# A change to a kernel

A Trainium2 kernel in Tile. Each change is traced through the code before it is run; then its result is given, and at the end why.

## The inputs

The reference program's inputs, by name, type and shape:

~~~text
x: float32 [64, 64, 512]
cond_1024: float32 [64, 256]
L0_cond_W3: float32 [256, 512]
L0_cond_b3: float32 [512]
L0_cond_W2: float32 [512, 512]
L0_cond_b2: float32 [512]
L0_ffn_W_base: float32 [512, 512]
L0_ffn_b_base: float32 [512]
L0_ffn_A_s: float32 [512, 16]
L0_ffn_B_s: float32 [16, 512]
L0_ffn_A_r: float32 [6, 512, 16]
L0_ffn_B_r: float32 [6, 16, 512]
L0_ffn_W_router: float32 [512, 6]
L0_ffn_b_router: float32 [6]
~~~

## The kernel

This version passes the check below.

~~~python
from contextlib import ExitStack
import concourse.bass as bass
import concourse.tile as tile
from concourse import mybir
from concourse.bass import ts
from concourse.masks import make_identity
from concourse._compat import with_exitstack
F32 = mybir.dt.float32
AF = mybir.ActivationFunctionType
ALU = mybir.AluOpType
AX = mybir.AxisListType
PSUM = bass.MemoryType.PSUM
P = 128
B, N, D, Q = 64, 64, 512, 256
E, R, TOP_K = 6, 16, 2
T = B * N
TB = 512
NB = T // (2 * TB)
BB = 2 * TB // N
NH = N // 2
NS = TB // P
NC = D // P
KH = NC // 2
DH = D // 2
NQ = Q // P
G = E + 1
GR = G * R
HC = GR + E
@with_exitstack
def adaln_ffn(ctx: ExitStack, tc: tile.TileContext, xa, x0, x1, head, w3, w2, wb, a, bcat, br, outT):
    nc = tc.nc
    const = ctx.enter_context(tc.tile_pool(name="const", bufs=1))
    xpool = ctx.enter_context(tc.tile_pool(name="x", bufs=3))
    vpool = ctx.enter_context(tc.tile_pool(name="v", bufs=2))
    mid = ctx.enter_context(tc.tile_pool(name="mid", bufs=1))
    tmp = ctx.enter_context(tc.tile_pool(name="tmp", bufs=2))
    tmp1 = ctx.enter_context(tc.tile_pool(name="tmp1", bufs=1))
    small = ctx.enter_context(tc.tile_pool(name="small", bufs=1))
    ps_p = ctx.enter_context(tc.tile_pool(name="ps_p", bufs=6, space=PSUM))
    ps_h = ctx.enter_context(tc.tile_pool(name="ps_h", bufs=1, space=PSUM))
    outTv = outT.rearrange("k c h p t -> p c k h t")
    xs, vs, ss = {}, {}, {}
    def load_x(k):
        xs[k] = xpool.tile([P, NC, 2, TB], F32, tag="x", name=f"x_{k}")
        for c in range(NC):
            nc.sync.dma_start(xs[k][:, c].rearrange("p h t -> p (h t)"), x1[k - 1, c])
    def first_rows(c):
        return xs[0][:, c].rearrange("p (g h n) -> p g h n", g=2 if c else 4, h=2)
    def rows(k, f, h):
        return first_rows(f)[:, :, h] if k == 0 else split(xs[k][:, f, h])
    def split(t, g=2):
        return t.rearrange("p (g n) -> p g n", g=g)
    def loaded(src, shape, name):
        t = const.tile(shape, F32, tag=name, name=name)
        nc.sync.dma_start(t, src)
        return t
    def load_weight(src, name):
        t = const.tile([P, NC, D], F32, tag=name, name=name)
        for c in range(NC):
            nc.sync.dma_start(t[:, c, :], src[ts(c, P), :])
        return t
    NH0 = NQ * B + 3 * NC
    head_sb = const.tile([P, NH0 + NQ * P], F32, tag="head_sb", name="head_sb")
    cond_sb = head_sb[:, : NQ * B].rearrange("p (c b) -> p c b", c=NQ)
    b3_sb, b2_sb, bb_sb = (head_sb[:, NQ * B + n * NC : NQ * B + (n + 1) * NC] for n in range(3))
    w3_sb = const.tile([P, NC - 1, NQ, P], F32, tag="w3_sb", name="w3_sb")
    w3_of = [head_sb[:, NH0:].rearrange("p (c f) -> p c f", c=NQ)] + [w3_sb[:, f] for f in range(NC - 1)]
    w2_sb = const.tile([P, NC, D], F32, tag="w2_sb", name="w2_sb")
    xs[0] = xpool.tile([P, NC, 2 * TB], F32, tag="x", name="x_0")
    ones = nc.const_aps.tensor(1.0, (P, TB), mybir.dt.bfloat16)
    scratch = const.tile([P, 1], F32, tag="scratch", name="scratch")
    def load_x0(c, g):
        nc.sync.dma_start(xs[0][:, c, ts(g, TB)], x0[2 * c + g - 1])
    def load_xa(n):
        nc.sync.dma_start(xs[0][:, 0, ts(n, TB // 2)], xa[n])
    def load_w2(c):
        nc.sync.dma_start(w2_sb[:, c, :], w2[ts(c, P), :])
    nc.sync.dma_start(head_sb, head)
    nc.scalar.activation(scratch, ones[:, :1], AF.Relu)
    load_xa(0)
    load_w2(0)
    load_xa(1)
    nc.sync.dma_start(w3_sb, w3)
    for c in range(1, NC):
        load_x0(c, 0)
        load_w2(c)
        load_x0(c - 1, 1)
    load_x0(NC - 1, 1)
    a_sb = loaded(a, [P, NC, HC], "a_sb")
    br_sb = loaded(br.partition_broadcast(P), [P, E], "br_sb")
    wb_sb = load_weight(wb, "wb_sb")
    bcat_sb = loaded(bcat, [GR, D], "bcat_sb")
    load_x(1)
    load_x(2)
    ident = const.tile([P, P], F32, tag="ident", name="ident")
    make_identity(nc, ident)
    tri = const.tile([P, E, E], F32, tag="tri", name="tri")
    nc.gpsimd.memset(tri, 0.0)
    for e in range(1, E):
        nc.gpsimd.memset(tri[:, e, :e], 1.0)
    def weight_sums(w, name):
        b11, b12 = w[:, :KH, :DH], w[:, :KH, DH:]
        b21, b22 = w[:, KH:, :DH], w[:, KH:, DH:]
        t = [const.tile([P, KH, DH], F32, tag=f"{name}_{i}", name=f"{name}_{i}") for i in range(4)]
        steps = [
            lambda: nc.vector.tensor_tensor(t[0], b12, b11, ALU.subtract),
            lambda: nc.vector.tensor_tensor(t[1], b22, t[0], ALU.subtract),
            lambda: nc.vector.tensor_tensor(t[2], b22, b12, ALU.subtract),
            lambda: nc.vector.tensor_tensor(t[3], b21, t[1], ALU.subtract),
        ]
        return {1: b11, 2: b21, 3: b22, 4: t[3], 5: t[0], 6: t[1], 7: t[2]}, steps
    def product(ps, i, j, w, s, start=True):
        for c in range(KH):
            nc.tensor.matmul(
                ps, w[i][:, c, ts(j, P)], s[i][:, c, :], start=start and c == 0, stop=c == KH - 1,
                skip_group_check=True,
            )
    q_sb = const.tile([P, NC, B], F32, tag="q_sb", name="q_sb")
    def idle(n):
        p = ps_p.tile([P, TB], F32, tag="pp", name="idle")
        for _ in range(n):
            nc.tensor.matmul(p, ones[:, :P], ones, start=True, stop=True)
    def embed(fs, name):
        pq = ps_h.tile([P, len(fs), B], F32, tag="ph", name=name)
        for n, f in enumerate(fs):
            for c in range(NQ):
                nc.tensor.matmul(
                    pq[:, n], w3_of[f][:, c], cond_sb[:, c, :], start=(c == 0), stop=(c == NQ - 1)
                )
        for n, f in enumerate(fs):
            nc.scalar.activation(q_sb[:, f, :], pq[:, n], AF.Relu, bias=b3_sb[:, f : f + 1])
    def modulate(k):
        vs[k] = v = vpool.tile([P, NC, 2, TB], F32, tag="v", name=f"v_{k}")
        vsum = small.tile([P, NC, BB], F32, tag="vsum", name=f"vsum_{k}")
        nq = small.tile([P, NC, BB], F32, tag="nq", name=f"nq_{k}")
        def sums(c):
            xc = xs[k][:, c].rearrange("p h (b n) -> p b h n", n=NH)
            q = q_sb[:, c, ts(k, BB)]
            nc.vector.tensor_scalar(nq[:, c], q, float(N), None, ALU.mult)
            nc.vector.tensor_reduce(vsum[:, c, :], xc, AX.XY, ALU.add)
            nc.vector.tensor_tensor(vsum[:, c, :], vsum[:, c, :], q, ALU.mult)
        def batches(c, lo, hi):
            for b in range(lo, hi):
                nc.scalar.activation(
                    v[:, c, :, ts(b, NH)], xs[k][:, c, :, ts(b, NH)], AF.Identity,
                    bias=vsum[:, c, b : b + 1], scale=nq[:, c, b : b + 1],
                )
        n = BB // 4
        parts = [(c, lo) for c in range(NC) for lo in range(0, BB, n)]
        steps = [lambda: sums(0)]
        for m, (c, lo) in enumerate(parts):
            if lo == 0 and c + 1 < NC:
                steps.append(lambda c=c, lo=lo: (sums(c + 1), batches(c, lo, lo + n)))
            else:
                steps.append(lambda c=c, lo=lo: batches(c, lo, lo + n))
        return steps
    def batches_of(c, lo, hi):
        x = first_rows(c)
        n = BB // x.shape[1]
        x = x[:, lo // n, :, lo % n * NH : (lo % n + hi - lo) * NH]
        return x.rearrange("p h (b n) -> p h b n", n=NH)
    def batch_sums(vsum, c, lo, hi):
        n = min(hi - lo, BB // first_rows(c).shape[1])
        for b in range(lo, hi, n):
            xc = batches_of(c, b, b + n).rearrange("p h b n -> p b h n")
            nc.vector.tensor_reduce(vsum[:, c, b : b + n], xc, AX.XY, ALU.add)
    def modulate_group(v, vsum, c, lo, hi):
        nb = hi - lo
        batch_sums(vsum, c, lo, hi)
        xc = batches_of(c, lo, hi)
        vc = v[:, c, :, lo * NH : hi * NH].rearrange("p h (b n) -> p h b n", n=NH)
        sc = vsum[:, c, lo:hi]
        for h in range(2):
            nc.vector.scalar_tensor_tensor(
                vc[:, h], xc[:, h], float(N), sc.unsqueeze(2).to_broadcast([P, nb, NH]), ALU.mult, ALU.add
            )
        q = q_sb[:, c, lo:hi].unsqueeze(1).unsqueeze(3).to_broadcast([P, 2, nb, NH])
        nc.vector.tensor_tensor(vc, vc, q, ALU.mult)
    def modulate_scalar(v, vsum, nq, c, lo, hi):
        batch_sums(vsum, c, lo, hi)
        nc.vector.tensor_scalar(nq[:, c, lo:hi], q_sb[:, c, lo:hi], float(N), None, ALU.mult)
        nc.vector.tensor_tensor(vsum[:, c, lo:hi], vsum[:, c, lo:hi], q_sb[:, c, lo:hi], ALU.mult)
        for b in range(lo, hi):
            nc.scalar.activation(
                v[:, c, :, ts(b, NH)], batches_of(c, b, b + 1)[:, :, 0], AF.Identity,
                bias=vsum[:, c, b : b + 1], scale=nq[:, c, b : b + 1],
            )
    def row_sums(a, name, cols=slice(0, TB)):
        a11, a12, a21, a22 = a[:, :KH, 0, cols], a[:, KH:, 0, cols], a[:, :KH, 1, cols], a[:, KH:, 1, cols]
        s = [mid.tile([P, KH, TB], F32, tag=f"{name}{i}", name=f"{name}{i}")[:, :, cols] for i in range(4)]
        steps = [
            lambda: nc.vector.tensor_tensor(s[0], a21, a22, ALU.add),
            lambda: nc.vector.tensor_tensor(s[1], s[0], a11, ALU.subtract),
            lambda: nc.vector.tensor_tensor(s[2], a11, a21, ALU.subtract),
            lambda: nc.vector.tensor_tensor(s[3], a12, s[1], ALU.subtract),
        ]
        return {1: a11, 2: a12, 3: s[3], 4: a22, 5: s[0], 6: s[1], 7: s[2]}, steps
    behind = []
    def fill(n):
        for _ in range(min(n, len(behind))):
            behind.pop(0)()
    def prepare(k):
        behind.extend(modulate(k))
        ss[k], steps = row_sums(vs[k], "s")
        behind.extend(steps)
    def relu(y, f, h, src, cols=slice(0, TB)):
        nc.scalar.activation(y[:, f, h, cols], src, AF.Relu, bias=b2_sb[:, f : f + 1])
    def first_mixed(y):
        vs[0] = v = vpool.tile([P, NC, 2, TB], F32, tag="v", name="v_0")
        vsum = small.tile([P, NC, BB], F32, tag="vsum", name="vsum_0")
        nq = small.tile([P, NC, BB], F32, tag="nq", name="nq_0")
        half, cols = BB // 2, BB // 2 * NH
        other = slice(cols, TB)
        s, s_steps = row_sums(v, "s", other)
        def part(p, c, f, lo, hi):
            nc.tensor.matmul(
                p[:, :, lo * NH : hi * NH], w2_sb[:, c, ts(f, P)], v[:, c, :, lo * NH : hi * NH],
                start=(c == 0 and lo == 0), stop=(c == NC - 1), skip_group_check=True,
            )
        def without_sums(c):
            for j in range(KH):
                nc.tensor.matmul(
                    px[j], w2_sb[:, c, ts(j, P)], v[:, c, 0, other], start=(c == 0), stop=(c % KH == KH - 1),
                    skip_group_check=True,
                )
            if c == KH - 1:
                for j in range(KH):
                    nc.scalar.copy(p1[j], px[j])
        idle(8)
        embed([0], "pq0")
        idle(2)
        p0 = [ps_p.tile([P, 2, cols], F32, tag="pp", name=f"py_{f}") for f in range(NC)]
        px = [ps_p.tile([P, cols], F32, tag="pp", name=f"yx_0_{j}") for j in range(KH)]
        p1 = [mid.tile([P, cols], F32, tag=f"p1_{j}", name=f"p1_0_{j}") for j in range(KH)]
        for c in range(NC):
            pieces = ((0, half // 2), (half // 2, half)) if c == 0 else ((0, half),)
            for lo, hi in pieces:
                modulate_group(v, vsum, c, lo, hi)
                for f in range(NC):
                    part(p0[f], c, f, lo, hi)
                if c == 0 and lo == 0:
                    embed(range(1, NC), "pq")
            if c > 0:
                modulate_scalar(v, vsum, nq, c - 1, half, BB)
            if c == NC - 1:
                modulate_scalar(v, vsum, nq, c, half, BB)
            if c > 1:
                without_sums(c - 2)
        for f in range(NC):
            nc.scalar.activation(y[:, f, :, :cols], p0[f], AF.Relu, bias=b2_sb[:, f : f + 1])
        for c in range(NC - 2, NC):
            without_sums(c)
        for step in t2_steps + s_steps:
            step()
        behind.extend(tb_steps)
        prepare(1)
        fill(1)
        for j in range(KH):
            relu(y, j, 0, px[j], other)
        for j in range(KH):
            f1, f2 = j, KH + j
            bank = lambda n: ps_p.tile([P, cols], F32, tag="pp", name=f"y{n}_0_{j}")
            temp = lambda n: tmp.tile([P, TB], F32, tag=n, name=f"{n}_0_{j}")[:, :cols]
            py, pw, pz = bank("y"), bank("w"), bank("z")
            u, r, r1, r2 = temp("u"), temp("u22"), temp("u21"), temp("u12")
            product(py, 6, j, t2, s)
            nc.vector.tensor_tensor(u, py, p1[j], ALU.add)
            product(pw, 5, j, t2, s)
            nc.vector.tensor_tensor(r, pw, u, ALU.add)
            product(pz, 7, j, t2, s)
            nc.vector.tensor_tensor(r, pz, r, ALU.add)
            relu(y, f2, 1, r, other)
            fill(1)
            product(pw, 3, j, t2, s, start=False)
            nc.vector.tensor_tensor(r2, pw, u, ALU.add)
            relu(y, f2, 0, r2, other)
            fill(1)
            product(pz, 4, j, t2, s, start=False)
            nc.vector.tensor_tensor(r1, pz, u, ALU.add)
            relu(y, f1, 1, r1, other)
            fill(1)
    def first_seven(k, y):
        s = ss[k]
        if k + 1 < NB:
            prepare(k + 1)
        for j in range(KH):
            f1, f2 = j, KH + j
            bank = lambda n: ps_p.tile([P, TB], F32, tag="pp", name=f"y{n}_{k}_{j}")
            temp = lambda n, pool=tmp: pool.tile([P, TB], F32, tag=n, name=f"{n}_{k}_{j}")
            px, py, pw, pz = bank("x"), bank("y"), bank("w"), bank("z")
            p1, u, r, r1, r2 = temp("p1", tmp1), temp("u"), temp("u22"), temp("u21"), temp("u12")
            product(px, 1, j, t2, s)
            nc.scalar.copy(p1, px)
            product(py, 6, j, t2, s)
            nc.vector.tensor_tensor(u, py, p1, ALU.add)
            fill(1)
            product(pw, 5, j, t2, s)
            nc.vector.tensor_tensor(r, pw, u, ALU.add)
            fill(1)
            product(pz, 7, j, t2, s)
            nc.vector.tensor_tensor(r, pz, r, ALU.add)
            relu(y, f2, 1, r)
            fill(2)
            product(px, 2, j, t2, s, start=False)
            relu(y, f1, 0, px)
            product(pw, 3, j, t2, s, start=False)
            nc.vector.tensor_tensor(r2, pw, u, ALU.add)
            relu(y, f2, 0, r2)
            fill(1)
            product(pz, 4, j, t2, s, start=False)
            nc.vector.tensor_tensor(r1, pz, u, ALU.add)
            relu(y, f1, 1, r1)
            fill(1)
    w = const.tile([P, 2 * NS, G], F32, tag="w", name="w")
    nc.gpsimd.memset(w[:, :, 0:1], 1.0)
    def gate(k, ph):
        shape = [P, 2 * NS, E]
        lg = small.tile(shape, F32, tag="lg", name=f"lg_{k}")
        nc.vector.tensor_tensor(
            lg, ph[:, :, GR:HC], br_sb.unsqueeze(1).to_broadcast(shape), ALU.add
        )
        mx = small.tile([P, 2 * NS], F32, tag="mx", name=f"mx_{k}")
        nc.vector.tensor_reduce(mx, lg, AX.X, ALU.max)
        nc.vector.tensor_tensor(lg, lg, mx.unsqueeze(2).to_broadcast(shape), ALU.subtract)
        g = small.tile(shape, F32, tag="g", name=f"g_{k}")
        nc.scalar.activation(g, lg, AF.Exp)
        sm = small.tile([P, 2 * NS], F32, tag="sm", name=f"sm_{k}")
        nc.vector.tensor_reduce(sm, g, AX.X, ALU.add)
        rs = small.tile([P, 2 * NS], F32, tag="rs", name=f"rs_{k}")
        nc.vector.reciprocal(rs, sm)
        nc.vector.tensor_tensor(g, g, rs.unsqueeze(2).to_broadcast(shape), ALU.mult)
        pair = [P, 2 * NS, E, E]
        gj = g.unsqueeze(2).to_broadcast(pair)
        ge = g.unsqueeze(3).to_broadcast(pair)
        gt = small.tile(pair, F32, tag="gt", name=f"gt_{k}")
        eq = small.tile(pair, F32, tag="eq", name=f"eq_{k}")
        nc.vector.tensor_tensor(eq, gj, ge, ALU.is_equal)
        nc.vector.tensor_tensor(gt, gj, ge, ALU.is_gt)
        nc.vector.tensor_tensor(eq, eq, tri.unsqueeze(1).to_broadcast(pair), ALU.mult)
        nc.vector.tensor_tensor(gt, gt, eq, ALU.add)
        rank = small.tile(shape, F32, tag="rank", name=f"rank_{k}")
        nc.vector.tensor_reduce(rank, gt, AX.X, ALU.add)
        nc.vector.scalar_tensor_tensor(w[:, :, 1:G], rank, float(TOP_K), g, ALU.is_lt, ALU.mult)
    def second(k, y, ph):
        sy = sys_[k]
        ps, p1s, us, us22, us21, us12 = {}, {}, {}, {}, {}, {}
        def prod(i, j, name, start=True):
            if start:
                ps[name, j] = ps_p.tile([P, TB], F32, tag="pp", name=f"o{name}_{k}_{j}")
            product(ps[name, j], i, j, tb, sy, start=start)
        def temp(n, j, pool=tmp):
            return pool.tile([P, TB], F32, tag=n, name=f"o{n}_{k}_{j}")
        def copy_p1(j):
            p1s[j] = temp("p1", j, tmp1)
            nc.scalar.copy(p1s[j], ps["x", j])
        def add_u(j):
            us[j] = temp("u", j)
            nc.vector.tensor_tensor(us[j], ps["y", j], p1s[j], ALU.add)
            us22[j], us21[j], us12[j] = temp("u22", j), temp("u21", j), temp("u12", j)
            for t, f, h in ((us22, KH + j, 1), (us21, j, 1), (us12, KH + j, 0)):
                x = rows(k, f, h)
                nc.gpsimd.tensor_tensor(split(t[j], x.shape[1]), split(us[j], x.shape[1]), x, ALU.add)
        def add_r(j):
            nc.vector.tensor_tensor(us22[j], ps["z", j], us22[j], ALU.add)
        def routed(name, j, f, hw):
            nc.tensor.matmul(
                ps[name, j], bcat_sb[:, ts(f, P)], hw, start=False, stop=True, skip_group_check=True
            )
        def finish(f, h, p, add):
            g = add.shape[1]
            nc.vector.scalar_tensor_tensor(add, split(p, g), bb_sb[:, f : f + 1], add, ALU.add, ALU.add)
            nc.sync.dma_start(split(outTv[:, f, k, h], g), add)
        def part(p, cols, i, start):
            for c in range(KH):
                nc.tensor.matmul(
                    p[:, cols], tb[i][:, c, ts(1, P)], sy[i][:, c, cols], start=start and c == 0, stop=False,
                    skip_group_check=True,
                )
        def last_routed(p, cols, hw):
            nc.tensor.matmul(
                p[:, cols], bcat_sb[:, ts(KH + 1, P)], hw[:GR, cols], start=False, stop=True,
                skip_group_check=True,
            )
        def leave(p, cols, h, add, queue):
            f = KH + 1
            nc.vector.scalar_tensor_tensor(
                add[:, cols], p[:, cols], bb_sb[:, f : f + 1], add[:, cols], ALU.add, ALU.add
            )
            queue.dma_start(outTv[:, f, k, h, cols], add[:, cols])
        left = [9]
        def share():
            fill(-(-len(behind) // left[0]))
            left[0] -= 1
        gate(k, ph)
        prod(1, 0, "x")
        copy_p1(0)
        prod(6, 0, "y")
        add_u(0)
        hw = small.tile([P, 2 * NS, GR], F32, tag="hw", name=f"hw_{k}")
        nc.vector.tensor_tensor(
            hw.rearrange("p s (g r) -> p s g r", r=R),
            ph[:, :, :GR].rearrange("p s (g r) -> p s g r", r=R),
            w.unsqueeze(3).to_broadcast([P, 2 * NS, G, R]),
            ALU.mult,
        )
        share()
        prod(7, 0, "z")
        prod(2, 0, "x", start=False)
        add_r(0)
        prod(1, 1, "x")
        copy_p1(1)
        share()
        prod(4, 0, "z", start=False)
        prod(6, 1, "y")
        add_u(1)
        share()
        prod(7, 1, "z")
        pt = ps_h.tile([P, 2 * NS, P], F32, tag="ph", name=f"pt_{k}")
        hwT = small.tile([P, 2, TB], F32, tag="hwT", name=f"hwT_{k}")
        for s in range(2 * NS):
            nc.tensor.transpose(pt[:GR, s, :], hw[:, s, :], ident)
        for h in range(2):
            nc.scalar.copy(hwT[:GR, h], pt[:GR, ts(h, NS)].rearrange("p s t -> p (s t)"))
        hwd = small.tile([P, TB], F32, tag="hwd", name=f"hwd_{k}")
        nc.gpsimd.tensor_tensor(hwd[:GR], hwT[:GR, 0], hwT[:GR, 1], ALU.subtract)
        prod(5, 0, "w")
        add_r(1)
        share()
        routed("x", 0, 0, hwT[:GR, 0])
        finish(0, 0, ps["x", 0], rows(k, 0, 0))
        routed("z", 0, 0, hwT[:GR, 1])
        finish(0, 1, ps["z", 0], split(us21[0]))
        routed("w", 0, KH, hwT[:GR, 1])
        finish(KH, 1, ps["w", 0], split(us22[0]))
        share()
        if k < NB - 1:
            prod(5, 1, "w")
            routed("w", 1, KH + 1, hwT[:GR, 1])
            finish(KH + 1, 1, ps["w", 1], split(us22[1]))
        else:
            last = [(ps_p.tile([P, TB], F32, tag="pp", name=f"last_{lo}"), slice(lo, hi), queue)
                    for lo, hi, queue in ((0, 3 * P, nc.sync), (3 * P, TB, nc.scalar))]
            for p, cols, queue in last:
                part(p, cols, 5, True)
                last_routed(p, cols, hwT[:, 1])
                leave(p, cols, 1, us22[1], queue)
        share()
        prod(2, 1, "x", start=False)
        routed("x", 1, 1, hwT[:GR, 0])
        finish(1, 0, ps["x", 1], rows(k, 1, 0))
        share()
        prod(4, 1, "z", start=False)
        routed("z", 1, 1, hwT[:GR, 1])
        finish(1, 1, ps["z", 1], split(us21[1]))
        share()
        prod(3, 0, "w", start=False)
        routed("w", 0, KH, hwd[:GR])
        finish(KH, 0, ps["w", 0], split(us12[0]))
        share()
        if k < NB - 1:
            prod(3, 1, "w", start=False)
            routed("w", 1, KH + 1, hwd[:GR])
            finish(KH + 1, 0, ps["w", 1], split(us12[1]))
            return
        for p, cols, queue in last:
            part(p, cols, 3, False)
            last_routed(p, cols, hwd)
            leave(p, cols, 0, us12[1], queue)
    sys_ = {}
    t2, t2_steps = weight_sums(w2_sb, "t2")
    tb, tb_steps = weight_sums(wb_sb, "tb")
    for k in range(NB):
        y = mid.tile([P, NC, 2, TB], F32, tag="y", name=f"y_{k}")
        if k == 0:
            first_mixed(y)
        else:
            first_seven(k, y)
        ph = ps_h.tile([P, 2 * NS, P], F32, tag="ph", name=f"ph_{k}")
        for h, s in ((0, 0), (0, 1), (1, 0), (1, 1), (0, 2), (0, 3), (1, 2), (1, 3)):
            for c in range(NC):
                nc.tensor.matmul(
                    ph[:, h * NS + s, :HC], y[:, c, h, ts(s, P)], a_sb[:, c, :],
                    start=(c == 0), stop=(c == NC - 1),
                )
        sys_[k], steps = row_sums(y, "sy")
        for step in steps:
            step()
        if k == 0:
            fill(4)
        second(k, y, ph)
        if k + 3 < NB:
            load_x(k + 3)
def kernel(**inputs):
    import numpy as np
    import concourse.bacc as bacc
    from concourse.bass_utils import run_bass_kernel_spmd
    i = {n: np.asarray(v) for n, v in inputs.items()}
    chunked = lambda b: b.reshape(NC, P).T
    a = np.concatenate(
        [i["L0_ffn_A_s"], i["L0_ffn_A_r"].transpose(1, 0, 2).reshape(D, E * R), i["L0_ffn_W_router"]], axis=1
    )
    w3 = i["L0_cond_W3"].reshape(NQ, P, NC, P).transpose(1, 2, 0, 3)
    grouped = lambda g: i["x"][:BB].reshape(g, BB // g, 2, NH, D).transpose(4, 0, 2, 1, 3).reshape(NC, P, 2 * TB)
    xa = grouped(4)[0, :, :TB].reshape(P, 2, TB // 2).transpose(1, 0, 2)
    first = np.concatenate([grouped(4)[:1], grouped(2)[1:]])
    rest = i["x"][BB:].reshape(NB - 1, BB, 2, NH, D).transpose(4, 0, 2, 1, 3).reshape(D, -1)
    host = {
        "xa": xa,
        "x0": first.reshape(NC, P, 2, TB).transpose(0, 2, 1, 3).reshape(2 * NC, P, TB)[1:],
        "x1": rest.reshape(NC, P, NB - 1, 2 * TB).transpose(2, 0, 1, 3),
        "head": np.concatenate(
            [i["cond_1024"].T.reshape(NQ, P, B).transpose(1, 0, 2).reshape(P, NQ * B)]
            + [chunked(i[n]) for n in ("L0_cond_b3", "L0_cond_b2", "L0_ffn_b_base")]
            + [w3[:, 0].reshape(P, NQ * P)], axis=1
        ),
        "w3": w3[:, 1:],
        "w2": i["L0_cond_W2"],
        "wb": i["L0_ffn_W_base"],
        "a": a.reshape(NC, P, HC).transpose(1, 0, 2),
        "bcat": np.concatenate([i["L0_ffn_B_s"], i["L0_ffn_B_r"].reshape(E * R, D)], axis=0),
        "br": i["L0_ffn_b_router"],
    }
    nc = bacc.Bacc("TRN2", target_bir_lowering=False, num_devices=1)
    arrays, args = {}, []
    for name, v in host.items():
        v = np.ascontiguousarray(v)
        arrays[f"in_{name}_dram"] = v
        args.append(
            nc.dram_tensor(f"in_{name}_dram", v.shape, mybir.dt.from_np(v.dtype), kind="ExternalInput").ap()
        )
    args.append(nc.dram_tensor("out_dram", (NB, NC, 2, P, TB), F32, kind="ExternalOutput").ap())
    with tile.TileContext(nc) as tc, tc.manual_schedule():
        adaln_ffn(tc, *args)
    r = run_bass_kernel_spmd(nc, [arrays], core_ids=[0])
    out = r.results[0]["out_dram"].reshape(NB, NC, 2, P, BB, NH).transpose(0, 4, 2, 5, 1, 3)
    return np.ascontiguousarray(out).reshape(B, N, D)
~~~

## The check

Each version is built for the chip and then run in the instruction-level simulator with its race detector on. The run must end, and the outputs must be finite and agree with the reference within bounds. A version can fail by a data race, a semaphore race, a deadlock, NaN or inf, wrong values, a read of memory that it has not written, or a refusal by the build. The simulator fills memory that was never written with NaN and refuses most reads of bytes that still belong to an earlier tile. Tile gives a tile its slot at its first write; tiles of one tag take their slots in the order in which the code first writes them, while other ready work may be reordered; a deadlock over slots is found when the kernel is built.

## Change 1, to the kernel above

~~~diff
--- before.py
+++ after.py
@@ -33,7 +33,7 @@
     xpool = ctx.enter_context(tc.tile_pool(name="x", bufs=3))
     vpool = ctx.enter_context(tc.tile_pool(name="v", bufs=2))
     mid = ctx.enter_context(tc.tile_pool(name="mid", bufs=1))
-    tmp = ctx.enter_context(tc.tile_pool(name="tmp", bufs=2))
+    tmp = ctx.enter_context(tc.tile_pool(name="tmp", bufs=1))
     tmp1 = ctx.enter_context(tc.tile_pool(name="tmp1", bufs=1))
     small = ctx.enter_context(tc.tile_pool(name="small", bufs=1))
     ps_p = ctx.enter_context(tc.tile_pool(name="ps_p", bufs=6, space=PSUM))
@@ -101,14 +101,15 @@
     def weight_sums(w, name):
         b11, b12 = w[:, :KH, :DH], w[:, :KH, DH:]
         b21, b22 = w[:, KH:, :DH], w[:, KH:, DH:]
-        t = [const.tile([P, KH, DH], F32, tag=f"{name}_{i}", name=f"{name}_{i}") for i in range(4)]
+        all_t = const.tile([P, 4, KH, DH], F32, tag=name, name=name)
+        t = [all_t[:, i] for i in range(4)]
         steps = [
             lambda: nc.vector.tensor_tensor(t[0], b12, b11, ALU.subtract),
             lambda: nc.vector.tensor_tensor(t[1], b22, t[0], ALU.subtract),
             lambda: nc.vector.tensor_tensor(t[2], b22, b12, ALU.subtract),
             lambda: nc.vector.tensor_tensor(t[3], b21, t[1], ALU.subtract),
         ]
-        return {1: b11, 2: b21, 3: b22, 4: t[3], 5: t[0], 6: t[1], 7: t[2]}, steps
+        return {1: b11, 2: b21, 3: b22, 4: t[3], 5: t[0], 6: t[1], 7: t[2], "sums": all_t}, steps
     def product(ps, i, j, w, s, start=True):
         for c in range(KH):
             nc.tensor.matmul(
@@ -187,14 +188,17 @@
             )
     def row_sums(a, name, cols=slice(0, TB)):
         a11, a12, a21, a22 = a[:, :KH, 0, cols], a[:, KH:, 0, cols], a[:, :KH, 1, cols], a[:, KH:, 1, cols]
-        s = [mid.tile([P, KH, TB], F32, tag=f"{name}{i}", name=f"{name}{i}")[:, :, cols] for i in range(4)]
+        all_s = mid.tile([P, 4, KH, TB], F32, tag=name, name=name)
+        s = [all_s[:, i, :, cols] for i in range(4)]
         steps = [
             lambda: nc.vector.tensor_tensor(s[0], a21, a22, ALU.add),
             lambda: nc.vector.tensor_tensor(s[1], s[0], a11, ALU.subtract),
             lambda: nc.vector.tensor_tensor(s[2], a11, a21, ALU.subtract),
             lambda: nc.vector.tensor_tensor(s[3], a12, s[1], ALU.subtract),
         ]
-        return {1: a11, 2: a12, 3: s[3], 4: a22, 5: s[0], 6: s[1], 7: s[2]}, steps
+        return {1: a11, 2: a12, 3: s[3], 4: a22, 5: s[0], 6: s[1], 7: s[2], "sums": all_s}, steps
+    def temps(name):
+        return {n: tmp.tile([P, KH, TB], F32, tag=n, name=f"{n}_{name}") for n in ("u", "u22", "u21", "u12")}
     behind = []
     def fill(n):
         for _ in range(min(n, len(behind))):
@@ -203,6 +207,65 @@
         behind.extend(modulate(k))
         ss[k], steps = row_sums(vs[k], "s")
         behind.extend(steps)
+        if k == NB - 1:
+            prepare_inner(k)
+    def prepare_inner(k):
+        vectors = nc.vector.tensor_tensor
+        t_flat = xpool.tile([P, NC, 2, TB], F32, tag="x", name="inner_t").rearrange("p c h t -> p (c h t)")
+        at = {i: n for n, i in enumerate((5, 6, 7, 4, 1, 2, 3))}
+        inner_t = t_flat[:, : 4 * 7 * P].rearrange("p (n o m) -> p n o m", n=4, o=7)
+        def t_of(o, n):
+            w, a = t2[o], at[o]
+            b = {1: w[:, 0, :P], 2: w[:, 1, :P], 3: w[:, 1, P:]}
+            return b[n] if n in b else inner_t[:, {5: 0, 6: 1, 7: 2, 4: 3}[n], a]
+        w_low = w2_sb.rearrange("p (o k) m -> p o k m", k=KH)
+        groups = ((slice(0, 4), lambda c, m: t2["sums"][:, :, c, ts(m, P)]),
+                  (slice(4, 6), lambda c, m: w_low[:, :, c, ts(m, P)]),
+                  (slice(6, 7), lambda c, m: t2[3][:, c, ts(m, P)].unsqueeze(1)))
+        t_steps = []
+        for o, b in groups:
+            t = [inner_t[:, n, o] for n in range(4)]
+            t_steps += [
+                lambda t=t, b=b: vectors(t[0], b(0, 1), b(0, 0), ALU.subtract),
+                lambda t=t, b=b: vectors(t[1], b(1, 1), t[0], ALU.subtract),
+                lambda t=t, b=b: vectors(t[2], b(1, 1), b(0, 1), ALU.subtract),
+                lambda t=t, b=b: vectors(t[3], b(1, 0), t[1], ALU.subtract),
+            ]
+        for n, step in enumerate(t_steps):
+            m, other = 2 + n, behind[2 + n]
+            behind[m] = lambda step=step, other=other: (other(), step())
+        R2 = TB // 2
+        s = {}
+        def places():
+            s["sums"] = vpool.tile([P, NC, 2, TB], F32, tag="v", name="inner_s").rearrange(
+                "p c h t -> p (c h t)").rearrange("p (n o t) -> p n o t", n=4, o=4)
+            s["first"] = small.tile([P, 4, 1, R2], F32, tag="inner_s1", name="inner_s1")
+        def late_places():
+            late = mid.tile([P, 4, KH, TB], F32, tag="sy", name="inner_late").rearrange("p n k t -> p (n k t)")
+            s["late"] = late[:, : 8 * R2].rearrange("p (n o t) -> p n o t", n=4, o=2)
+            s["e3"] = late[:, 8 * R2 : 12 * R2].rearrange("p (j t) -> p j t", j=KH)
+        sources = (("first", lambda c, r: vs[k][:, c, 0, ts(r, R2)].unsqueeze(1)),
+                   ("sums", lambda c, r: ss[k]["sums"][:, :, c, ts(r, R2)]),
+                   ("late", lambda c, r: vs[k][:, KH + c, :, ts(r, R2)]))
+        s_steps = [places]
+        for g, a in sources:
+            s_steps += [
+                lambda g=g, a=a: vectors(s[g][:, 0], a(0, 1), a(1, 1), ALU.add),
+                lambda g=g, a=a: vectors(s[g][:, 1], s[g][:, 0], a(0, 0), ALU.subtract),
+                lambda g=g, a=a: vectors(s[g][:, 2], a(0, 0), a(0, 1), ALU.subtract),
+                lambda g=g, a=a: vectors(s[g][:, 3], a(1, 0), s[g][:, 1], ALU.subtract),
+            ]
+        behind.extend(s_steps[:-4])
+        where = {1: ("first", 0), 2: ("late", 0), 4: ("late", 1), 5: ("sums", 0), 6: ("sums", 1), 7: ("sums", 2),
+                 3: ("sums", 3)}
+        def s_of(o, n):
+            a = ss[k][o]
+            direct = {1: a[:, 0, :R2], 2: a[:, 1, :R2], 4: a[:, 1, R2:]}
+            if n in direct:
+                return direct[n]
+            g, i = where[o]
+            return s[g][:, {5: 0, 6: 1, 7: 2, 3: 3}[n], i]
+        inner.update(t=t_of, s=s_of, e3=lambda: s["e3"], late=[late_places] + s_steps[-4:])
     def relu(y, f, h, src, cols=slice(0, TB)):
         nc.scalar.activation(y[:, f, h, cols], src, AF.Relu, bias=b2_sb[:, f : f + 1])
     def first_mixed(y):
@@ -257,10 +320,11 @@
         fill(1)
         for j in range(KH):
             relu(y, j, 0, px[j], other)
+        pairs = temps("0")
         for j in range(KH):
             f1, f2 = j, KH + j
             bank = lambda n: ps_p.tile([P, cols], F32, tag="pp", name=f"y{n}_0_{j}")
-            temp = lambda n: tmp.tile([P, TB], F32, tag=n, name=f"{n}_0_{j}")[:, :cols]
+            temp = lambda n: pairs[n][:, j, :cols]
             py, pw, pz = bank("y"), bank("w"), bank("z")
             u, r, r1, r2 = temp("u"), temp("u22"), temp("u21"), temp("u12")
             product(py, 6, j, t2, s)
@@ -281,14 +345,15 @@
             fill(1)
     def first_seven(k, y):
         s = ss[k]
-        if k + 1 < NB:
-            prepare(k + 1)
+        prepare(k + 1)
+        pairs = temps(k)
         for j in range(KH):
             f1, f2 = j, KH + j
             bank = lambda n: ps_p.tile([P, TB], F32, tag="pp", name=f"y{n}_{k}_{j}")
-            temp = lambda n, pool=tmp: pool.tile([P, TB], F32, tag=n, name=f"{n}_{k}_{j}")
+            temp = lambda n: pairs[n][:, j]
             px, py, pw, pz = bank("x"), bank("y"), bank("w"), bank("z")
-            p1, u, r, r1, r2 = temp("p1", tmp1), temp("u"), temp("u22"), temp("u21"), temp("u12")
+            p1 = tmp1.tile([P, TB], F32, tag="p1", name=f"p1_{k}_{j}")
+            u, r, r1, r2 = temp("u"), temp("u22"), temp("u21"), temp("u12")
             product(px, 1, j, t2, s)
             nc.scalar.copy(p1, px)
             product(py, 6, j, t2, s)
@@ -311,6 +376,133 @@
             nc.vector.tensor_tensor(r1, pz, u, ALU.add)
             relu(y, f1, 1, r1)
             fill(1)
+    def first_inner(k, y):
+        order = (1, 5, 6, 7, 2, 3, 4)
+        late = inner["late"]
+        late.pop(0)()
+        pairs, e3 = temps(k), inner["e3"]()
+        p1, p5, u, v7 = (pairs[n] for n in ("u", "u22", "u21", "u12"))
+        plus = {1: None, 5: None, 6: p1, 7: u, 2: p1, 3: e3, 4: v7}
+        out = {1: p1, 5: p5, 6: u, 7: v7, 2: p1, 3: e3, 4: v7}
+        lo, hi = slice(0, TB // 2), slice(TB // 2, TB)
+        bank = {}
+        add = lambda o, a, b: nc.vector.tensor_tensor(o, a, b, ALU.add)
+        def open_banks(t):
+            for n in "ab":
+                bank[n, t] = ps_p.tile([P, TB], F32, tag="pp", name=f"i{n}_{t}")
+        def q(n, t):
+            o = order[t]
+            b, cols = {1: ("a", lo), 2: ("a", lo), 5: ("a", hi), 3: ("a", hi), 6: ("b", lo), 7: ("b", hi), 4: ("b", hi)}[n]
+            nc.tensor.matmul(
+                bank[b, t][:, cols], inner["t"](o, n), inner["s"](o, n), start=n == 1, stop=True,
+                skip_group_check=True,
+            )
+        def seed_y(t):
+            nc.scalar.copy(bank["b", t][:, lo], bank["a", t][:, lo])
+        def seed_z(t):
+            nc.scalar.copy(bank["b", t][:, hi], bank["b", t][:, lo])
+        def take_w5(t):
+            o = order[t]
+            r, w5 = out[o][:, 1, hi], bank["a", t][:, hi]
+            if plus[o] is None:
+                nc.scalar.copy(r, w5)
+            else:
+                add(r, w5, plus[o][:, 1, hi])
+        def take_u(t):
+            o = order[t]
+            c, y = out[o][:, 1, lo], bank["b", t][:, lo]
+            if plus[o] is None:
+                nc.scalar.copy(c, y)
+            else:
+                add(c, y, plus[o][:, 1, lo])
+        def take_22(t):
+            r = out[order[t]][:, 1, hi]
+            add(r, bank["b", t][:, hi], r)
+        def take_1(t):
+            o = order[t]
+            a, c, e = bank["a", t], out[o], plus[o]
+            if e is c:
+                add(c[:, :, lo], a.rearrange("p (j t) -> p j t", j=KH), c[:, :, lo])
+                return
+            if e is None:
+                nc.scalar.copy(c[:, 0, lo], a[:, lo])
+            else:
+                add(c[:, 0, lo], a[:, lo], e[:, 0, lo])
+            add(c[:, 1, lo], a[:, hi], c[:, 1, lo])
+        def take_21(t):
+            o = order[t]
+            c, z, e = out[o][:, 0, hi], bank["b", t][:, hi], plus[o]
+            if e is None:
+                nc.scalar.copy(c, z)
+            else:
+                add(c, z, e[:, 0, hi])
+        def relus(c, f, h, cols=slice(0, TB), js=range(KH)):
+            for j in js:
+                relu(y, f + j, h, c[:, j, cols], cols)
+        open_banks(0)
+        open_banks(1)
+        for t in range(2):
+            q(1, t)
+            q(5, t)
+            seed_y(t)
+            take_w5(t)
+        for step in late:
+            step()
+        q(2, 0)
+        q(6, 0)
+        take_u(0)
+        seed_z(0)
+        q(3, 0)
+        q(6, 1)
+        take_u(1)
+        seed_z(1)
+        q(7, 0)
+        take_22(0)
+        q(2, 1)
+        for t in range(2, 7):
+            open_banks(t)
+            take_1(t - 2)
+            q(1, t)
+            q(5, t)
+            seed_y(t)
+            q(4, t - 2)
+            take_21(t - 2)
+            q(7, t - 1)
+            take_22(t - 1)
+            if t > 2:
+                take_u(t - 1)
+            take_w5(t)
+            q(3, t - 1)
+            q(6, t)
+            seed_z(t)
+            if t > 2:
+                q(2, t - 1)
+            if order[t - 2] == 6:
+                for cols in (hi, lo):
+                    nc.gpsimd.tensor_tensor(e3[:, :, cols], u[:, :, cols], p5[:, :, cols], ALU.add)
+            if order[t - 2] == 7:
+                for cols in (lo, hi):
+                    nc.gpsimd.tensor_tensor(p5[:, :, cols], v7[:, :, cols], p5[:, :, cols], ALU.add)
+            if order[t - 2] == 2:
+                relus(p1, 0, 0)
+        take_1(5)
+        relus(e3, KH, 0, lo)
+        q(4, 5)
+        take_21(5)
+        relus(e3, KH, 0, hi)
+        q(7, 6)
+        take_22(6)
+        take_u(6)
+        relus(p5, KH, 1)
+        q(3, 6)
+        q(2, 6)
+        take_1(6)
+        relus(v7, 0, 1, lo)
+        def rest():
+            q(4, 6)
+            take_21(6)
+            relus(v7, 0, 1, hi)
+        return rest
     w = const.tile([P, 2 * NS, G], F32, tag="w", name="w")
     nc.gpsimd.memset(w[:, :, 0:1], 1.0)
     def gate(k, ph):
@@ -348,10 +540,11 @@
             if start:
                 ps[name, j] = ps_p.tile([P, TB], F32, tag="pp", name=f"o{name}_{k}_{j}")
             product(ps[name, j], i, j, tb, sy, start=start)
-        def temp(n, j, pool=tmp):
-            return pool.tile([P, TB], F32, tag=n, name=f"o{n}_{k}_{j}")
+        pairs = temps(f"o{k}")
+        def temp(n, j):
+            return pairs[n][:, j]
         def copy_p1(j):
-            p1s[j] = temp("p1", j, tmp1)
+            p1s[j] = tmp1.tile([P, TB], F32, tag="p1", name=f"op1_{k}_{j}")
             nc.scalar.copy(p1s[j], ps["x", j])
         def add_u(j):
             us[j] = temp("u", j)
@@ -466,17 +659,23 @@
             part(p, cols, 3, False)
             last_routed(p, cols, hwd)
             leave(p, cols, 0, us12[1], queue)
-    sys_ = {}
+    sys_, inner = {}, {}
     t2, t2_steps = weight_sums(w2_sb, "t2")
     tb, tb_steps = weight_sums(wb_sb, "tb")
     for k in range(NB):
         y = mid.tile([P, NC, 2, TB], F32, tag="y", name=f"y_{k}")
         if k == 0:
             first_mixed(y)
+        elif k < NB - 1:
+            first_seven(k, y)
         else:
-            first_seven(k, y)
+            rest = first_inner(k, y)
         ph = ps_h.tile([P, 2 * NS, P], F32, tag="ph", name=f"ph_{k}")
-        for h, s in ((0, 0), (0, 1), (1, 0), (1, 1), (0, 2), (0, 3), (1, 2), (1, 3)):
+        inner_last = k == NB - 1
+        for n, (h, s) in enumerate(((0, 0), (0, 1), (0, 2), (0, 3), (1, 0), (1, 1), (1, 2), (1, 3)) if inner_last
+                     else ((0, 0), (0, 1), (1, 0), (1, 1), (0, 2), (0, 3), (1, 2), (1, 3))):
+            if inner_last and n == 2:
+                rest()
             for c in range(NC):
                 nc.tensor.matmul(
                     ph[:, h * NS + s, :HC], y[:, c, h, ts(s, P)], a_sb[:, c, :],
~~~

### Trace

1. The diff in order.
 - `tmp` goes from bufs=2 to 1. `weight_sums` and `row_sums` each use one tile holding four sums, exposed as "sums". `temps` makes [P, 2, 512] pairs under tags u, u22, u21, u12.
 - `prepare_inner` adds `inner_t` (tag x), `inner_s` (tag v), `inner_s1` (small), `inner_late` (tag sy), and new steps in `behind`.
 - `first_mixed`, `first_seven` and `second` use pairs. `prepare(k + 1)` becomes unconditional.
 - `first_inner` adds a second Winograd level for k=3, with PSUM tiles ia_t and ib_t of tag pp.
 - The main loop selects `first_inner`, reorders the ph groups, and calls `rest()` at n=2.

2. Space, per partition in bytes.
 - const: 1600+3072+8192+32+1888+32+8192+2048+512+160+8192+8192+1024+224 = 43360.
 - x 49152, v 32768. mid: y 16384, s 16384, sy 16384, p1_0/p1_1 2048 = 51200.
 - tmp 4·4096 = 16384, as before. tmp1 2048.
 - small: 256+256+192+32+192+32+32+1152+1152+192+3584+4096+2048 = 13216, plus `inner_s1` at 4·256·4 = 4096.
 - The total is 212224. The Trainium skill's SBUF page gives 224 KiB less 16 KiB, which is 212992. The 768 spare bytes must hold the constants behind `const_aps`; their size is not printed. Small per-partition constants fit.

3. Does `behind` have the indices used? The ninth `share()` of `second(1)` runs with left=1 and empties it. `prepare(3)` adds 17 modulate steps and 4 row-sum steps, 21 in all. Three groups of 4 give 12 `t_steps`, so indices 2..13 exist. Nine more steps follow, 30 in total. `first_seven(2)` fills 12, leaving 18; the nine shares run 2 each. All inner sums except the late ones are issued before k=3.

4. Slots of the reused tags.
 - x: the order is x_0, x_1, x_2, x_3, inner_t, so the last needs a third release. x_1's last readers and output DMAs are in `second(1)`, issued before `first_seven(2)`.
 - v: `inner_s` follows v_3 and needs v_2's slot. v_2 is last read by the products of `first_seven(2)`, while `places` runs at behind index 21, in `second(2)`.
 - sy: `inner_late` comes after `second(2)`, and sy_3 is first written after the ph loop, past `rest()`.
 - tmp: `rest()` reads v7 before `second(3)` writes its pair. No later tile is needed by an earlier reader, so no slot cycle appears.

5. Weight sums. `at` puts 5,6,7,4 at 0..3, matching t[0], t[1], t[2], t[3] in "sums". Slots 4 and 5 hold b11 and b21, which `w_low` gives at o=0 and 1 with columns 0..255. Slot 6 takes `t2[3]`, b22. The four subtractions match the outer ones. Both sides are [P,4,128], [P,2,128] or [P,1,128]. `inner_t` uses 3584 of 4096 floats.

6. Row sums. a(c, r) gives a21 as a(0,1) and a12 as a(1,0), so the four steps match. In "late", index o is h, and `where` maps 2 to h=0 and 4 to h=1, as a12 and a22 require. `inner_s` is 4·4·256 = 4096 floats. `late` takes floats 0..2047 and e3 takes 2048..3071, with no overlap. `late.pop(0)()` sets s["e3"] before `inner["e3"]()`; the late DVE steps come before q(2,·) of outer products 2 and 4.

7. PSUM bits. Only `q(1,t)` has start. It clears bank a, `q(5,t)` then overwrites the upper half, and q(2) and q(3) add. Bank b has no start: `seed_y` writes it from ScalarE and q(6) must add. By the Trainium skill's PSUM page, ScalarE leaves the bits alone, and a matmul adds only where they are set. Is that so? In `second(2)` products write all 512 columns on 128 partitions, leaving their banks' bits set. Inside `first_inner`, an old bank a had its low half set by q(1) and its high half by q(5), and an old bank b was never cleared. The 256-column tiles of k=0 could leave the upper bits clear, but `first_seven` and `second` for k=1,2, plus `second(0)`, push over thirty full tiles through six slots. An idle slot would be needed to break this, and nothing printed makes one; the pool's exact choice is not printed.

8. Bank lifetimes. At trip t, tiles of t-2, t-1 and t occupy six slots. For t=2 all are 0..2. For t=3, tile 0 must be free: `q(4,0)` and `take_21(0)` were issued in trip 2. For t=6, tile 3 finished in trip 5. First writes are a_t then b_t, in creation order, and ph has its own banks.

9. One inner product. a low is P1, and `seed_y` reads it before q(2). b low becomes P1+P6 = u. `seed_z` copies u to b high, q(7) adds, and `take_22` reads u+P7 before q(4). a high is P5, read by `take_w5` before q(3). The results are C11=P1+P2, C12=P5+P3+u, C22=u+P7+P5, C21=u+P7+P4, the outer formulas. Loop counts: q(3) covers 0, then 1..5 in the loop, then 6; q(2) covers 0,1, then 2..5, then 6; q(4) covers 0..4, then 5, then 6 in `rest`.

10. Outer combination and in-place hazards.
 - `take_w5(2)` reads p1[:,1,hi] after `take_22(0)`. `take_u(2)` in trip 3 reads p1[:,1,lo] after `take_1(0)` in trip 2.
 - In trip 4 `take_w5(4)` changes p1[:,1,hi], whose reader ran in trip 2. `take_21(2)` reads only p1[:,0,hi], changed in trip 6.
 - e3 = u + p5 at the end of trip 4; u's last piece, `take_21(2)`, is in trip 4, and p5's in trip 3. `take_w5(5)` comes after it.
 - p5 += v7 at the end of trip 5, after `take_21(3)` and before `take_w5(6)` changes v7. Tile orders Pool against Vector here.
 - `e is c` holds for 2, 3 and 4, since both dictionaries hold the same objects; the pair add then uses c[:,1,lo] from `take_u`.

11. Relu and ph. p1 is read in trip 6, e3 low after `take_1(5)` and high after `take_21(5)`, p5 after its add, v7 low after `take_1(6)` and high in `rest`. The first two ph groups need h=0, all written. `rest` precedes every h=1 group.

12. Operand legality. Each new DVE add has at most one PSUM input, GpSimd operands are in SBUF, the ScalarE PSUM writes are fp32, and the matmuls are K=128, M=128, N=256 within one bank. Shapes agree. The second level adds some fp32 rounding; the printed lines give no bound it would exceed.

13. Forecast: no fault is established. The riskiest new access is q(6,t) adding onto the ScalarE seed in bank b, closed by the full-width products and by `q(5,t)`. What remains is the 768-byte margin and rounding near the top-2 choice. The version should pass.

Verdict before the run: it passes the check (chance of passing: 82 in 100).

### Result

The version passed the check. It also gave the right result on a Trainium2 chip.

## Why change 1 passed

A near version deadlocked:

~~~text
DeadlockException: Deadlock detected!
Tile inner_s_low_1162 (needed by I-1164, InstTensorTensor from kernel.py::254) is waiting for a slot of tag 'w2_sb' of pool 'const' (bufs=1); all of that tag's slots are held by w2_sb_86.
If the tiles on a line above must be live at the same time, raise bufs= for their tag or give some of them another tag.
  line 727, in kernel: with tile.TileContext(nc) as tc, tc.manual_schedule():
~~~

From that version to this one:

~~~diff
--- before.py
+++ after.py
@@ -240,13 +240,12 @@
             s["sums"] = vpool.tile([P, NC, 2, TB], F32, tag="v", name="inner_s").rearrange(
                 "p c h t -> p (c h t)").rearrange("p (n o t) -> p n o t", n=4, o=4)
-            s["low"] = const.tile([P, NC, D], F32, tag="w2_sb", name="inner_s_low").rearrange(
-                "p c d -> p (c d)").rearrange("p (n o t) -> p n o t", n=4, o=2)
-            rest = const.tile([P, 4, KH, DH], F32, tag="t2", name="inner_s_rest").rearrange("p n k d -> p (n k d)")
-            s["one"] = rest[:, : 4 * R2].rearrange("p (n o t) -> p n o t", n=4, o=1)
-            s["e3"] = rest[:, 4 * R2 :].rearrange("p (j t) -> p j t", j=KH)
-        v_low = vs[k].rearrange("p (o k) h t -> p o k h t", k=KH)
-        sources = (("low", lambda c, r: v_low[:, :, c, 0, ts(r, R2)]),
+            s["first"] = small.tile([P, 4, 1, R2], F32, tag="inner_s1", name="inner_s1")
+        def late_places():
+            late = mid.tile([P, 4, KH, TB], F32, tag="sy", name="inner_late").rearrange("p n k t -> p (n k t)")
+            s["late"] = late[:, : 8 * R2].rearrange("p (n o t) -> p n o t", n=4, o=2)
+            s["e3"] = late[:, 8 * R2 : 12 * R2].rearrange("p (j t) -> p j t", j=KH)
+        sources = (("first", lambda c, r: vs[k][:, c, 0, ts(r, R2)].unsqueeze(1)),
                    ("sums", lambda c, r: ss[k]["sums"][:, :, c, ts(r, R2)]),
-                   ("one", lambda c, r: ss[k][4][:, c, ts(r, R2)].unsqueeze(1)))
+                   ("late", lambda c, r: vs[k][:, KH + c, :, ts(r, R2)]))
         s_steps = [places]
         for g, a in sources:
@@ -257,6 +256,7 @@
                 lambda g=g, a=a: vectors(s[g][:, 3], a(1, 0), s[g][:, 1], ALU.subtract),
             ]
-        behind.extend(s_steps)
-        where = {1: ("low", 0), 2: ("low", 1), 4: ("one", 0), 5: ("sums", 0), 6: ("sums", 1), 7: ("sums", 2), 3: ("sums", 3)}
+        behind.extend(s_steps[:-4])
+        where = {1: ("first", 0), 2: ("late", 0), 4: ("late", 1), 5: ("sums", 0), 6: ("sums", 1), 7: ("sums", 2),
+                 3: ("sums", 3)}
         def s_of(o, n):
             a = ss[k][o]
@@ -266,5 +266,5 @@
             g, i = where[o]
             return s[g][:, {5: 0, 6: 1, 7: 2, 3: 3}[n], i]
-        inner.update(t=t_of, s=s_of, e3=lambda: s["e3"])
+        inner.update(t=t_of, s=s_of, e3=lambda: s["e3"], late=[late_places] + s_steps[-4:])
     def relu(y, f, h, src, cols=slice(0, TB)):
         nc.scalar.activation(y[:, f, h, cols], src, AF.Relu, bias=b2_sb[:, f : f + 1])
@@ -379,4 +379,6 @@
     def first_inner(k, y):
         order = (1, 5, 6, 7, 2, 3, 4)
+        late = inner["late"]
+        late.pop(0)()
         pairs, e3 = temps(k), inner["e3"]()
         p1, p5, u, v7 = (pairs[n] for n in ("u", "u22", "u21", "u12"))
@@ -445,4 +447,6 @@
             seed_y(t)
             take_w5(t)
+        for step in late:
+            step()
         q(2, 0)
         q(6, 0)
~~~

The place most likely to break is the slot claim of the inner row sums. The near version put `inner_s_low` under tag `w2_sb`, a `const` pool with bufs=1. Its first write is in `behind`, which is emptied inside `second(2)`. `t_of` still hands out views of `w2_sb` for outer products 1, 2 and 3 (`w[:, 0, :P]` and its neighbours), and `first_inner` multiplies by them later. So the write waits for a slot whose readers come after it; the message names `w2_sb_86` as the holder. Its `rest` tile had the same shape of fault on tag `t2`, since products 4 to 7 read `t2` views directly; the message does not reach it.

This version claims only slots whose readers come earlier. `s["first"]` has its own tag `inner_s1`. `inner_s` takes v_2's slot, last read in `first_seven(2)`. `inner_late` takes tag `sy` through `late.pop(0)()` at the start of `first_inner`, after `second(2)` has issued the last products on sy_2, and `s_steps[:-4]` keeps its four writes out of `behind`. sy_3 is first written after `rest()`.

The rule, from the message and the stated check: a slot is given at first write, so every reader of the old tile must be able to finish without that write.

The trace in hindsight. The forecast was right. Step 4 decided it, with step 3's count: 21 steps plus 9, 12 filled in `first_seven(2)` and 18 left for nine shares, which puts `places` (index 21) in `second(2)`. One count in step 4 is false: "so the last needs a third release". With three slots, x_3 takes the first release and inner_t the second, x_1's. The space total recounts to 212224 bytes, 768 under 212992; the pass settles that the unprinted constants fit. It also settles the rounding doubt of step 12 for these inputs. Step 7's bank choice rested on the unprinted pool; the count of full tiles there is 40.

To carry over. When a change reuses a bufs=1 tag for a new tile, list every later reader of the old tile, views handed out through helper functions included, and compare the last of them with the place where the new tile's first write is really issued, counting through any queue of deferred steps.
